# A change to a kernel

A Trainium2 kernel in raw Bass. Each change is traced through the code before it is run; then its result is given, and at the end why.

## The inputs

From the reference program:

~~~python
kernel_name = 'mk_audio_tower_d1_tok_aud1d768_r4_1e7425'
~~~

The reference program's inputs, by name, type and shape:

~~~text
x: float32 [32, 40000]
L0_tok_mel_filters: float32 [40, 51]
L0_tok_dct: float32 [13, 40]
L0_tok_w_proj: float32 [13, 192]
L0_tok_b_proj: float32 [192]
L0_attn_norm1_w: float32 [192]
L0_attn_norm2_w: float32 [192]
L0_attn_wq: float32 [192, 512]
L0_attn_wk: float32 [192, 512]
L0_attn_wv: float32 [192, 192]
L0_attn_wo: float32 [192, 192]
L0_attn_bo: float32 [192]
L0_attn_u_param: float32 [8, 64]
L0_attn_v_param: float32 [8, 64]
L0_attn_w_pos: float32 [8, 64, 32]
L0_attn_w1: float32 [192, 384]
L0_attn_b1: float32 [384]
L0_attn_w2: float32 [384, 192]
L0_attn_b2: float32 [192]
L0_ffn_gate_weight: float32 [16, 192]
L0_ffn_Wg: float32 [16, 768, 192]
L0_ffn_Wu: float32 [16, 768, 192]
L0_ffn_Wd: float32 [16, 192, 768]
L0_ffn_Ws_g: float32 [384, 192]
L0_ffn_Ws_u: float32 [384, 192]
L0_ffn_Ws_d: float32 [192, 384]
~~~

## The kernel

This version passes the check below. Parts that the changes do not touch are left out, as marked.

~~~python
import math
from contextlib import ExitStack
import numpy as np
import concourse.bass as bass
from concourse import mybir
F32 = mybir.dt.float32
F32R = mybir.dt.float32r
ALU = mybir.AluOpType
ACT = mybir.ActivationFunctionType
AX_X = mybir.AxisListType.X
BATCH, AUDIO = 32, 40000
FRAME_LEN, FRAME_STEP = 100, 160
FRAMES = 1 + (AUDIO - FRAME_LEN) // FRAME_STEP
BINS = FRAME_LEN // 2 + 1
MELS, MFCC, D = 40, 13, 192
# ... lines 16 to 18 left out
DFF = 2 * D
# ... lines 20 to 32 left out
NDE = ND + 1
# ... lines 34 to 38 left out
SCALE = 1.0 / math.sqrt(DK)
# ... lines 40 to 69 left out
def tower(nc, w, sh, hx_d, bias_d, h1_d, xs_d, xnT_d, scT_d, sem, n_batch=BATCH):
# ... lines 71 to 75 left out
    with ctx:
# ... lines 77 to 88 left out
        n1w = sb("n1w", [128, 2])
        n2w = sb("n2w", [128, 2])
        b1 = sb("b1", [128, DFF // 128])
# ... lines 92 to 111 left out
        hsp = sb("hsp", [128, 2, 2, FRAMES], F32R)
# ... lines 113 to 137 left out
        gT = sb("gT", [128, DFF // 128, FRAMES])
# ... lines 139 to 151 left out
        tps = pb("tps", [128, 512])
# ... lines 153 to 161 left out
        t_hi = sem("t_hi")
        c_hi = sem("c_hi")
        fr_ld = sem("fr_ld")
        t_mm = sem("t_mm")
        t_ev = sem("t_ev")
        t_ch = sem("t_ch")
        hx_st = sem("hx_st")
        q_mm = sem("q_mm")
# ... lines 170 to 185 left out
        c_mm = sem("c_mm")
        c_ev = sem("c_ev")
# ... lines 188 to 197 left out
        T_USES, C_USES, D_USES, Q_USES = 4, 5, 3, 16
        T_CHAIN, C_CHAIN, D_CHAIN = 13, 6, 8
        QK_SLOT = {0: 0, 2: 1, 4: 2, 6: 3}
        QK_USE = [0, 4, 9, 13]
# ... lines 202 to 204 left out
        R_USE = [2, 3, 7, 8, 11, 12, 14, 15]
# ... lines 206 to 210 left out
        def q_freed(eng, b, use):
            wait(eng, q_ev[use % 2], 2 * (Q_USES // 2 * b + use // 2))
        def q_count(b, use):
            return 2 * (Q_USES // 2 * b + use // 2 + 1)
        def q_evacuated(eng, b, use):
            wait(eng, q_ev[use % 2], q_count(b, use))
        def folded(i, k):
            return (tps, cps)[i][:, k * 128:(k + 1) * 128].rearrange("q (p n) -> q p n", n=N_POS)
# ... lines 219 to 232 left out
        def bank2(ps, n, rows):
            return ps[0:rows, 0:2 * n].rearrange("p (t n) -> p t n", t=2)
        block = ctx.enter_context(nc.Block())
        @block.sync
        def _(sp):
# ... lines 238 to 248 left out
            loads = [
# ... lines 250 to 255 left out
                (n1w[:], w["n1w"]), (n2w[:], w["n2w"]), (b1[:], w["b1"]),
# ... lines 257 to 278 left out
            def body(bt, bq, bb_, bc, bd):
                if bb_ is None and bc is not None:
                    load_shared()
                for s in range(SLOTS):
                    if bt is not None and s == 0:
                        if not isinstance(bt, int) or bt > 0:
                            sp.wait_ge(t_mm, T_USES * bt - 3)
                            load_frames(bt)
                    if bb_ is not None and s + 2 < HEADS:
                        load_bias(bb_, s + 2)
                    br, pair = biases(s, bq, bb_)
# ... lines 290 to 303 left out
                    if bb_ is not None and s == 5:
                        apart(sp, READY, (hx_st, 32 * (bb_ + 1)), (c_xb, bb_))
                        sprayed(sp, hxl[:], hx_d[bass.ds(bb_ * FRAMES, FRAMES), :].rearrange("(t p) n -> p t n", p=TP), hxl_ld)
# ... lines 307 to 322 left out
        def _(pool):
# ... lines 324 to 332 left out
            pool.wait_ge(z_set, 7)
            def vz_copy(b, i):
                apart(pool, READY, (q_ev[0], q_count(b, V_USE[0])), (q_ev[1], q_count(b, V_USE[1])),
                      (pv_mm, HEADS * (b - 1) + 4 * i + 4))
                g.tensor_copy(vz[:, :, QUAD * i:QUAD * i + QUAD, 0:DV], vtmp[:, :, i * KD:(i + 1) * KD].rearrange("p t (h n) -> p t h n", h=4)).then_inc(vz_in, 1)
            def body(bt, bq, bb_, bc, bd):
                for s in range(SLOTS):
                    if bc is not None and s == 0:
                        apart(pool, READY, (r_inv, bc + 1), (inv_mm, bc))
                        g.tensor_copy(rinv_w[:].rearrange("p t h n -> p (t h) n"),
                                      rinv[:].rearrange("p t (h n) -> p (t h) n", n=1).to_broadcast([TP, NT * HEADS, VC])).then_inc(r_wide, 1)
                    if bd is not None and s == 0:
                        apart(pool, READY, (d_ch, D_CHAIN * bd + D_CHAIN))
                        g.tensor_copy(xs[:, :, D:256], xs[:, :, 128:D]).then_inc(x_dup, 1)
                    if bb_ is not None and s == 1:
                        vz_copy(bb_, 1)
                    if bc is not None and s == 1:
                        pool.wait_ge(hxl_ld, 32 * (bc + 1))
                        g.tensor_tensor(hxl[:], hxl[:], bb[:], ALU.add).then_inc(c_hb, 1)
                    if bc is not None and s == 3:
                        pool.wait_ge(c_ch, C_CHAIN * bc + 3)
                        g.tensor_tensor(c_y[:], c_v[:], power[:, 0:NT], ALU.pow).then_inc(c_ch, 1)
                    if bc is not None and s == 4:
                        apart(pool, READY, (c_ch, C_CHAIN * bc + C_CHAIN))
                        g.tensor_tensor(xb[:], x1[:], hxl[:, :, 0:D], ALU.add).then_inc(c_xb, 1)
                    if bc is not None and s == 7:
                        pool.wait_ge(d_ch, D_CHAIN * bc + 5)
                        g.tensor_tensor(d_y[:], d_v[:], power[:, 0:NT], ALU.pow).then_inc(d_ch, 1)
                    if bd is not None and s == 4:
                        pool.wait_ge(d_ev, D_USES * bd + 3)
                        g.dma_start(scT_d[:, bass.ds(bd * FRAMES, FRAMES)], scT[:]).then_inc(scT_st, 16)
                    if bt is not None and s == 5:
                        pool.wait_ge(t_ch, T_CHAIN * bt + 8)
                        g.tensor_tensor(t_y[:], t_v[:], power[:], ALU.pow).then_inc(t_ch, 1)
                    if bq is not None and s == 5:
                        vz_copy(bq, 0)
            rounds(pool, body)
            pool.wait_ge(scT_st, 16 * n_batch)
        @block.scalar
        def _(act):
            a = nc.scalar
            a.preload_act_table_set(EXP_SET)
            act.wait_ge(w_ld, W_LOADS)
            act.wait_ge(z_set, 7)
            for k in range(2):
                a.activation(wsp[:, 2 * k, 0:ALL_COLS], wraw[:, k], ACT.Copy).then_inc(w_hi, 1)
            act.wait_ge(fold_mm, 1)
            for k in range(2):
                for i in range(2):
                    a.activation(pos_cols(slice(0, 128), 2 * k, i), folded(i, k), ACT.Copy).then_inc(w_hi, 1)
            def shared_high():
                act.wait_ge(sh.ld, 16 * 8)
                for i in range(2):
                    a.activation(sh.wsp[:, i, 0], sh.wraw[:, i, 0], ACT.Copy).then_inc(sh.w_hi, 1)
                    a.activation(sh.wsp[:, i, 2], sh.wraw[:, i, 1], ACT.Copy).then_inc(sh.w_hi, 1)
                act.wait_ge(sh.x_ld[0], 48)
                for k in range(2):
                    a.activation(sh.xsp[:, 0, 0, k], sh.xraw[:, 0, k], ACT.Copy).then_inc(sh.x_hi, 1)
            def body(bt, bq, bb_, bc, bd):
                if bc is None and bd is not None:
                    shared_high()
                for s in range(SLOTS):
                    if bt is not None and s == 4 or bc is not None and s == 6:
                        tables_stale = True
                    else:
                        tables_stale = False
                    if bq is not None and s - 1 in QK_SLOT:
                        p = QK_SLOT[s - 1]
                        act.wait_ge(q_mm, Q_USES * bq + QK_USE[p] + 1)
                        ps = bank2(qps[QK_USE[p] % 2], FRAMES, 128)
                        wait(act, s_mm, HEADS * (bq - 1) + 2 * p + 2)
                        a.activation(qu[:, p], ps[:, 0], ACT.Identity, bias=ucol[:, p:p + 1]).then_inc(q_ev[QK_USE[p] % 2], 1)
                        a.activation(kk[:, p], ps[:, 1], ACT.Copy).then_inc(q_ev[QK_USE[p] % 2], 1)
                    if bc is not None and s == 1:
                        act.wait_ge(inv_mm, bc + 1)
                        wait(act, ot_ev, bc)
                        a.activation(inv_b[:], tps[:, 0:NK * FRAMES].rearrange("p (k n) -> p k n", k=NK), ACT.Copy).then_inc(inv_ev, 1)
                    br, pair = biases(s, bq, bb_)
                    if br is not None:
                        for h in (2 * pair, 2 * pair + 1):
# ... lines 413 to 418 stand in the diff
                        act.wait_ge(d_mm, D_USES * bd + 2)
                        a.activation(sige[:], cps[0:TP, 0:NT * EXPERTS].rearrange("p (t n) -> p t n", t=NT), ACT.Exp, scale=-1.0).then_inc(d_ev, 1)
                    if bb_ is not None:
                        n = HEADS * bb_ + s
                        for t in range(NT):
                            act.wait_ge(s_add, 2 * n + t + 1)
                            if t == 0:
                                wait(act, pt_mm, n - 1)
                                if s == 0:
                                    wait(act, r_inv, bb_)
                            a.activation(prob[:, s % 2, t], ssb[:, s % 2, t], ACT.Exp, bias=mx[:, s % 2, t:t + 1],
                                         scale=-1.0, accum_out=rs[:, t, s:s + 1]).then_inc(p_exp, 1)
                    if bt is not None and s == 1:
                        act.wait_ge(t_mm, T_USES * bt + 1)
                        a.activation(sq[:], tps[0:2 * BINS, 0:FRAMES], ACT.Square).then_inc(t_ev, 1)
                    if bc is not None and s == 3:
                        b0 = C_CHAIN * bc
                        act.wait_ge(c_ev, C_USES * bc + 1)
                        a.activation(junk[:], x1[:, 0], ACT.Square, accum_out=ss[:, 0:1]).then_inc(c_ch, 1)
                        act.wait_ge(c_ch, b0 + 1)
                        a.activation(junk[:], x1[:, 1], ACT.Square, accum_out=ss[:, 1:2]).then_inc(c_ch, 1)
                    if bt is not None and s == 3:
                        act.wait_ge(t_mm, T_USES * bt + 2)
                        a.activation(logmel[0:MELS], tps[0:MELS, 0:FRAMES], ACT.Ln, bias=tiny[:, 0:1]).then_inc(t_ev, 1)
                    if bc is not None and s == 4:
                        act.wait_ge(c_mm, C_USES * bc + 2)
                        ps = bank2(cps, FRAMES, 128)
                        for k in range(2):
                            a.activation(h2sp[:, 0, k], ps[:, k], ACT.Copy, scale=n2w[:, k:k + 1]).then_inc(c_hi, 1)
                    if bt is not None and s == 4:
                        act.wait_ge(t_mm, T_USES * bt + 3)
                        wait(act, hx_st, 32 * bt)
                        a.activation(hx[:, :, 0:D], bank2(tps, D, TP), ACT.Copy).then_inc(t_ev, 1)
                    if bc is not None and s == 5:
                        act.wait_ge(c_mm, C_USES * bc + 3)
# ... lines 454 to 461 stand in the diff
                            act.wait_ge(q_mm, Q_USES * bq + QK_USE[-1] + 1)
                        ps = bank2(tps, FRAMES, 128)
                        for k in range(2):
                            a.activation(hsp[:, 0, k], ps[:, k], ACT.Copy, scale=n1w[:, k:k + 1]).then_inc(t_hi, 1)
            rounds(act, body)
        @block.vector
        def _(dve):
            v = nc.vector
            dve.wait_ge(w_ld, W_LOADS)
            dve.wait_ge(z_set, 7)
            v.tensor_copy(bz[:], braw[:]).then_inc(ini, 1)
            for k, half in ((0, slice(0, 128)), (1, slice(64, 128))):
                dve.wait_ge(w_hi, k + 1)
                v.tensor_tensor(wsp[half, 1 + k, 0:ALL_COLS], wraw[half, k], wsp[half, 2 * k, 0:ALL_COLS].bitcast(F32), ALU.subtract).then_inc(ini, 1)
            dve.wait_ge(fold_mm, 1)
            v.tensor_copy(cq[:], qps[0][:, 0:PAIRS]).then_inc(ini, 1)
            v.tensor_copy(wmel[0:MELS], qps[1][0:MELS, 0:D]).then_inc(ini, 1)
            dve.wait_ge(w_hi, 6)
            for k, half in ((0, slice(0, 128)), (1, slice(64, 128))):
                for i in range(2):
                    v.tensor_tensor(pos_cols(half, 1 + k, i), folded(i, k)[half], pos_cols(half, 2 * k, i).bitcast(F32), ALU.subtract).then_inc(ini, 1)
            def pt_copy(b, h):
                if b is not None:
                    n = HEADS * b + h
                    dve.wait_ge(pt_mm, n + 1)
                    wait(dve, pv_mm, HEADS * b + h - h % QUAD)
                    v.tensor_copy(ptsb[:, h % QUAD], ptps[:]).then_inc(pt_ev, 1)
            def shared_low():
                for i in range(2):
                    for k, half in ((0, slice(0, 128)), (1, slice(64, 128))):
                        dve.wait_ge(sh.w_hi, 2 * i + k + 1)
                        v.tensor_tensor(sh.wsp[half, i, 1 + k], sh.wraw[half, i, k], sh.wsp[half, i, 2 * k].bitcast(F32), ALU.subtract).then_inc(sh.w_lo, 1)
                for k in range(2):
                    dve.wait_ge(sh.x_hi, k + 1)
                    v.tensor_tensor(sh.xsp[:, 0, 1, k], sh.xraw[:, 0, k], sh.xsp[:, 0, 0, k].bitcast(F32), ALU.subtract).then_inc(sh.x_lo, 1)
            def body(bt, bq, bb_, bc, bd):
                if bc is None and bd is not None:
                    shared_low()
                for s in range(SLOTS):
                    if bb_ is not None:
                        n = HEADS * bb_ + s
                        apart(dve, READY, (s_mm, n + 1), (bsk_ld[s % 4], 32 * (2 * bb_ + s // 4 + 1)),
                              (p_exp, 2 * (n - 1)))
                        for t in range(NT):
                            v.tensor_tensor_reduce(out=ssb[:, s % 2, t], in0=sps[s % 2][:, t], in1=bsk[:, s % 4, t],
                                                   scale=-SCALE, scalar=3.0e38, op0=ALU.add, op1=ALU.min,
                                                   accum_out=mx[:, s % 2, t:t + 1]).then_inc(s_add, 1)
                    if bc is not None and s == 0:
                        dve.wait_ge(p_exp, 2 * HEADS * (bc + 1))
                        wait(dve, r_wide, bc)
                        v.reciprocal(rinv[:].rearrange("p t h -> p (t h)"), rs[:].rearrange("p t h -> p (t h)")).then_inc(r_inv, 1)
                    if bc is not None and s == 3:
                        dve.wait_ge(c_mm, C_USES * bc + 1)
                        dve.wait_ge(c_hb, bc + 1)
                        v.tensor_tensor(x1[:], bank2(cps, D, TP), hxl[:, :, D:2 * D], ALU.add).then_inc(c_ev, 1)
                    if bd is not None and s == 1:
                        dve.wait_ge(d_mm, D_USES * bd + 1)
                        wait(dve, c_st, 80 * bd)
                        v.tensor_copy(xnT[:], bank2(cps, FRAMES, KD)).then_inc(d_ev, 1)
                    if bq is not None and s in QW_SLOT:
                        use = QW_USE[QW_SLOT[s]]
                        done = 4 * bq + 2 * QW_SLOT[s]
                        halves = slice(0, 64), slice(64, 128)
                        dve.wait_ge(q_mm, Q_USES * bq + use + 1)
                        for i in range(2):
                            p = 2 * QW_SLOT[s] + i
                            v.tensor_scalar(qw[halves[i], i], qps[use % 2][halves[i], 0:FRAMES], cq[halves[i], p:p + 1], None, ALU.add).then_inc(qw_hi, 1)
                        for i in range(2):
                            p = 2 * QW_SLOT[s] + i
                            dve.wait_ge(qw_hi, done + i + 1)
                            v.scalar_tensor_tensor(out=qw[halves[1 - i], i], in0=qps[use % 2][halves[i], 0:FRAMES], scalar=cq[halves[i], p:p + 1],
                                                   in1=qw[halves[i], i].bitcast(F32), op0=ALU.add, op1=ALU.subtract).then_inc(q_ev[use % 2], 1)
                    if bc is not None and s == 7:
                        dve.wait_ge(c_mm, C_USES * bc + 5)
                        dve.wait_ge(c_xb, bc + 1)
                        wait(dve, c_st, 80 * bc)
                        v.tensor_tensor(h1[:], bank2(cps, D, TP), xb[:], ALU.add).then_inc(c_ev, 1)
                    if s == 0:
# ... lines 540 to 545 stand in the diff
                        for t in range(NT):
                            v.bn_stats(c_stats[:, t], h1[:, t]).then_inc(d_ch, 1)
                        apart(dve, READY, (d_ch, b0 + 2))
                        for t in range(NT):
                            v.bn_aggr(c_mv[:, t], c_stats[:, t]).then_inc(d_ch, 1)
                        dve.wait_ge(d_ch, b0 + 4)
                        v.tensor_scalar(d_v[:], c_mv[:, :, 1], EPS, None, ALU.add).then_inc(d_ch, 1)
                    if bd is not None and s == 0:
                        b0 = D_CHAIN * bd
                        dve.wait_ge(d_ch, b0 + 6)
                        for t in range(NT):
                            v.tensor_scalar(xs[:, t, 0:D], h1[:, t], c_mv[:, t, 0:1], d_y[:, t:t + 1], ALU.subtract, ALU.mult).then_inc(d_ch, 1)
                    if bq is not None and s == 3:
                        for t in range(NT):
                            dve.wait_ge(q_mm, Q_USES * bq + V_USE[t] + 1)
                            if t == 0:
                                wait(dve, vz_in, 2 * bq)
                            v.tensor_copy(vtmp[:, t], qps[V_USE[t] % 2][0:TP, 0:D]).then_inc(q_ev[V_USE[t] % 2], 2)
                    if bc is not None and s == 1:
                        dve.wait_ge(pv_mm, HEADS * (bc + 1))
                        wait(dve, c_mm, C_USES * (bc - 1) + 1)
                        dve.wait_ge(inv_ev, bc + 1)
                        v.tensor_tensor(otsb[:], otps[:], inv_b[:], ALU.mult).then_inc(ot_ev, 1)
                    if bd is not None and s == 2:
                        dve.wait_ge(d_ev, D_USES * bd + 2)
                        v.tensor_scalar(sige[:], sige[:], 1.0, None, ALU.add).then_inc(c_sg, 1)
                        dve.wait_ge(c_sg, 2 * bd + 1)
                        v.reciprocal(xs[:, :, 256:SROW], sige[:]).then_inc(c_sg, 1)
                    if bc is not None and s == 3:
                        dve.wait_ge(c_ch, C_CHAIN * bc + 2)
                        v.tensor_scalar(c_v[:], ss[:], 1.0 / D, EPS, ALU.mult, ALU.add).then_inc(c_ch, 1)
                    if bd is not None and s == 3:
                        dve.wait_ge(d_mm, D_USES * bd + 3)
                        wait(dve, scT_st, 16 * bd)
                        v.tensor_copy(scT[:], cps[0:EXPERTS, 0:FRAMES]).then_inc(d_ev, 1)
                    if bc is not None and s == 3:
                        dve.wait_ge(c_ch, C_CHAIN * bc + 4)
                        for t in range(NT):
                            v.tensor_scalar(h2n[:, t, 0:D], x1[:, t], c_y[:, t:t + 1], None, ALU.mult)
                            v.tensor_scalar(h2n[:, t, D:256], x1[:, t, 128:D], c_y[:, t:t + 1], None, ALU.mult).then_inc(c_ch, 1)
                    if bc is not None and s == 4:
                        ps = bank2(cps, FRAMES, 128)
                        dve.wait_ge(c_hi, 2 * (bc + 1))
                        for k in range(2):
                            ins = v.scalar_tensor_tensor(out=h2sp[:, 1, k], in0=ps[:, k], scalar=n2w[:, k:k + 1], in1=h2sp[:, 0, k].bitcast(F32),
                                                         op0=ALU.mult, op1=ALU.subtract)
                        ins.then_inc(c_ev, 1)
                    if bt is not None and s == 5:
                        b0 = T_CHAIN * bt
                        dve.wait_ge(t_ev, T_USES * bt + 3)
                        for t in range(NT):
                            v.bn_stats(t_stats[:, t], hx[:, t, 0:D]).then_inc(t_ch, 1)
                        apart(dve, READY, (t_ch, b0 + 2))
                        for t in range(NT):
                            v.bn_aggr(t_mv[:, t], t_stats[:, t]).then_inc(t_ch, 1)
                        dve.wait_ge(t_ch, b0 + 4)
                        v.tensor_scalar(t_v[:, 0:NT], t_mv[:, :, 1], EPS, None, ALU.add).then_inc(t_ch, 1)
                        dve.wait_ge(t_ch, b0 + 5)
                        v.reciprocal(t_inv[:], t_v[:, 0:NT]).then_inc(t_ch, 1)
                        dve.wait_ge(t_ch, b0 + 6)
                        v.tensor_tensor(t_inv[:], t_inv[:], t_mv[:, :, 1], ALU.mult).then_inc(t_ch, 1)
                        dve.wait_ge(t_ch, b0 + 7)
                        v.tensor_scalar(t_v[:, NT:2 * NT], t_inv[:], EPS, None, ALU.add).then_inc(t_ch, 1)
                    if bt is not None and s == 6:
                        b0 = T_CHAIN * bt
                        wait(dve, hx_st, 32 * bt)
                        dve.wait_ge(t_ch, b0 + 9)
                        for t in range(NT):
                            v.tensor_scalar(hx[:, t, D:2 * D], hx[:, t, 0:D], t_mv[:, t, 0:1], t_y[:, t:t + 1], ALU.subtract, ALU.mult).then_inc(t_ch, 1)
                    if bt is not None and s == 6:
                        b0 = T_CHAIN * bt
                        for t in range(NT):
# ... lines 618 to 630 stand in the diff
            m = nc.tensor.matmul
            pe.wait_ge(w_ld, W_LOADS)
            for p in range(PAIRS):
                for k in range(2):
                    for i in range(2):
                        rows = slice(64 * i, 64 * i + 64)
                        m(folded(i, k)[:, p], wqT[rows, p, k * 128:(k + 1) * 128], wpz[rows, p, 0, i], start=True, stop=True)
            m(qps[1][0:MELS, 0:D], dct[:], wproj[:], start=True, stop=True)
            for p in range(PAIRS):
                ins = m(qps[0][:, p:p + 1], wpz[:, p].rearrange("d r i n -> d (r i n)"), vcol[:, p:p + 1], start=True, stop=True)
            ins.then_inc(fold_mm, 1)
            pe.wait_ge(ini, 9)
            pe.wait_ge(z_set, 7)
            def transposes(ps, src, s):
                rows = ps.shape[0]
                for k in range(NK):
                    for t in range(NT):
                        ins = nc.tensor.transpose(ps[:, k, t * TP:(t + 1) * TP], src[:, t, k * rows:(k + 1) * rows], ident[0:TP, 0:TP])
                ins.then_inc(s, 1)
            def natural(ps, lhsT, rhs, s):
                nk = rhs.shape[1]
                for t in range(NT):
                    for k in range(nk):
                        ins = m(ps[:, t], lhsT[:, k, t * TP:(t + 1) * TP], rhs[:, k], start=k == 0, stop=k == nk - 1)
                ins.then_inc(s, 1)
            def pair_scores(b, p):
                q_evacuated(pe, b, QK_USE[p])
                wait(pe, s_add, 2 * (HEADS * b + 2 * p))
                for t in range(NT):
                    for i in range(2):
                        rows = slice(64 * i, 64 * i + 64)
                        ins = m(sps[i][:, t], qu[rows, p, t * TP:(t + 1) * TP], kk[rows, p], start=True, stop=True)
                        if t == NT - 1:
                            ins.then_inc(s_mm, 1)
            def probs_T(b, h):
                if b is not None:
                    n = HEADS * b + h
                    pe.wait_ge(p_exp, 2 * n + 2)
                    wait(pe, pt_ev, n)
                    for j in range(NT):
                        for t in range(NT):
                            ins = nc.tensor.transpose(ptps[:, j, t * TP:(t + 1) * TP], prob[:, h % 2, t, j * TP:(j + 1) * TP], ident[0:TP, 0:TP])
                    ins.then_inc(pt_mm, 1)
            def row_inverses(bq, b):
                if b is not None:
                    pe.wait_ge(r_wide, b + 1)
                    if bq is not None:
                        pe.wait_ge(t_ev, T_USES * (bq + 1))
                    wait(pe, inv_ev, b)
                    for k in range(NK):
                        for t in range(NT):
                            each = rinv_w[:, t, QUAD * k:QUAD * k + QUAD].rearrange("p h n -> p (h n)")
                            ins = nc.tensor.transpose(tps[:, k * FRAMES + t * TP:k * FRAMES + (t + 1) * TP], each, ident[0:TP, 0:TP])
                    ins.then_inc(inv_mm, 1)
            def quad_values(b, k):
                if b is not None:
                    pe.wait_ge(vz_in, 2 * b + 1 + k)
                    if k == 0:
                        wait(pe, ot_ev, b)
                    pe.wait_ge(pt_ev, HEADS * b + QUAD * (k + 1))
                    for j in range(NT):
                        for i in range(QUAD):
                            ins = m(otps[VC * i:VC * i + VC, k], vz[:, j, QUAD * k + i], ptsb[:, i, j], start=j == 0, stop=j == NT - 1)
                            if j == NT - 1:
                                ins.then_inc(pv_mm, 1)
            def qk(b, p):
                q_freed(pe, b, QK_USE[p])
                if p == 0:
                    pe.wait_ge(t_ev, T_USES * (b + 1))
                ps = bank2(qps[QK_USE[p] % 2], FRAMES, 128)
                for i in range(2):
                    col = i * HEADS * DK + p * 128
                    for k, (wk, xp, xk) in enumerate(PARTS):
                        ins = m(ps[:, i], wsp[:, wk, col:col + 128], hsp[:, xp, xk], start=k == 0, stop=k == len(PARTS) - 1)
                ins.then_inc(q_mm, 1)
            def body(bt, bq, bb_, bc, bd):
                for s in range(SLOTS):
                    if bq is not None and s in QW_SLOT:
                        use = QW_USE[QW_SLOT[s]]
                        q_freed(pe, bq, use)
                        col = ALL_COLS + 128 * QW_SLOT[s]
                        for k, (wk, xp, xk) in enumerate(PARTS):
                            ins = m(qps[use % 2][:, 0:FRAMES], wsp[:, wk, col:col + 128], hsp[:, xp, xk], start=k == 0, stop=k == len(PARTS) - 1)
                        ins.then_inc(q_mm, 1)
                    if bb_ is not None and s % 2 == 0:
                        pair_scores(bb_, s // 2)
                    br, pair = biases(s, bq, bb_)
                    if br is not None:
                        for h in (2 * pair, 2 * pair + 1):
# ... lines 720 to 722 left out
                            ps = bank2(qps[R_USE[h] % 2], NDE, TP)
                            for t in range(NT):
                                ins = m(ps[:, t], qw[:, pair % 2, t * TP:(t + 1) * TP], bz[:, h % 2], start=True, stop=True)
                            ins.then_inc(q_mm, 1)
                    if s == 0:
                        probs_T(bc, HEADS - 1)
                    if s > 0:
                        probs_T(bb_, s - 1)
# ... lines 731 to 734 left out
                    if bd is not None and s == 0:
                        pe.wait_ge(d_ch, D_CHAIN * bd + D_CHAIN)
                        pe.wait_ge(c_ev, C_USES * bd + 5)
                        transposes(bank2(cps, FRAMES, KD), xs[:, :, 0:D], d_mm)
                    if s == 0:
                        row_inverses(bq, bc)
                    if bt is not None and s == 1:
                        wait(pe, t_ev, T_USES * bt)
# ... lines 743 to 745 left out
                        m(tps[0:2 * BINS, 0:FRAMES], dft[:], frames[:], start=True, stop=True).then_inc(t_mm, 1)
# ... lines 747 to 749 left out
                    if bt is not None and s == 2:
                        pe.wait_ge(t_ev, T_USES * bt + 1)
                        m(tps[0:MELS, 0:FRAMES], mel[:], sq[:], start=True, stop=True).then_inc(t_mm, 1)
                    if bq is not None and s == 2:
                        qk(bq, 1)
                    if bc is not None and s == 2:
# ... lines 756 to 758 left out
                        natural(bank2(cps, D, TP), otsb, wo, c_mm)
                    if bq is not None and s == 3:
                        for t in range(NT):
                            q_freed(pe, bq, V_USE[t])
                            for k, (wk, xp, xk) in enumerate(PARTS):
                                ins = m(qps[V_USE[t] % 2][0:TP, 0:D], hsp[:, xp, xk, t * TP:(t + 1) * TP], wsp[:, wk, slice(*COLS["wv"])], start=k == 0, stop=k == len(PARTS) - 1)
                            ins.then_inc(q_mm, 1)
                    if bd is not None and s == 3:
                        pe.wait_ge(c_sg, 2 * bd + 2)
                        if bc is not None:
                            pe.wait_ge(c_ev, C_USES * bc + 1)
# ... lines 770 to 772 left out
                    if bt is not None and s == 4:
                        pe.wait_ge(t_ev, T_USES * bt + 2)
                        ps = bank2(tps, D, TP)
                        for t in range(NT):
                            ins = m(ps[:, t], logmel[:, t * TP:(t + 1) * TP], wmel[:], start=True, stop=True)
                        ins.then_inc(t_mm, 1)
                    if bc is not None and s == 4:
# ... lines 780 to 782 left out
                        pe.wait_ge(c_ev, C_USES * bc + 1)
                        transposes(bank2(cps, FRAMES, 128), h2n, c_mm)
                    if bq is not None and s == 4:
                        qk(bq, 2)
                    if s == 4:
                        quad_values(bb_, 0)
                    if bc is not None and s == 5:
                        pe.wait_ge(c_ev, C_USES * bc + 2)
                        ps = bank2(cps, FRAMES, 128)
                        for j in range(DFF // 128):
                            col = COLS["w1"][0] + j * 128
                            if j == 2 and bt is not None:
                                pe.wait_ge(t_ev, T_USES * bt + 3)
                            for k, (wk, xp, xk) in enumerate(PARTS):
                                ins = m(ps[:, j] if j < 2 else tps[:, 0:FRAMES], wsp[:, wk, col:col + 128], h2sp[:, xp, xk], start=k == 0, stop=k == len(PARTS) - 1)
                            if j > 0:
                                ins.then_inc(c_mm, 1)
                    if bq is not None and s == 6:
                        qk(bq, 3)
                    if bc is not None and s == 6:
                        pe.wait_ge(c_ev, C_USES * bc + 4)
                        natural(bank2(cps, D, TP), gT, w2, c_mm)
                    if bt is not None and s == 7:
                        pe.wait_ge(t_ch, T_CHAIN * bt + T_CHAIN)
                        pe.wait_ge(t_ev, T_USES * bt + 3)
                        transposes(bank2(tps, FRAMES, 128), h1n, t_mm)
# ... lines 809 to 845 left out
def feed_forward(nc, w, sh, h1_d, xnT_d, scT_d, xs_d, idx_d, out_d, sem, n_exp=EXPERTS):
# ... lines 847 to 855 left out
    HALF = CAPACITY // 2
    HT = HALF // TP
    with ctx:
        ident = sb("ident", [128, 128])
        before = sb("before", [128, 128])
# ... lines 861 to 901 left out
        tps = tp[:, 0:HALF].rearrange("p (t n) -> p t n", n=TP)
# ... lines 903 to 920 left out
        t_hi = sem("e_t_hi")
# ... lines 922 to 929 left out
        t_mm = sem("e_t_mm")
        t_ev = sem("e_t_ev")
# ... lines 932 to 995 left out
                    for dst, src in ((before[:], w["before"]), (ident[:], w["ident"]), (iota[:], w["iota"]), (row[:], w["row"]), (tile[:], w["tile"])):
# ... lines 997 to 1017 left out
        def _(pool):
            g = nc.gpsimd
            last = pool.to_reg(TOKENS - 1)
            def gather(e):
                apart(pool, (c_ld, 80), (ig_ld, 16 * (e + 1)), (t_mm, TR * e), (sc_ev, e))
# ... lines 1023 to 1038 left out
        def _(act):
            a = nc.scalar
            def high(c, par):
                act.wait_ge(x_ld[par], 24 * (c - par) + 48)
                wait(act, s_h_ev, MS * (c - 1))
                for k in range(2):
                    a.activation(s_xsp[:, par, 0, k], s_xraw[:, par, k], ACT.Copy).then_inc(x_hi, 1)
            def weights_high(e):
                act.wait_ge(wgu_ld, 96 * (e + 1))
                wait(act, gu_mm, 2 * UNITS * e)
                for i in range(2):
                    a.activation(wsp[:, i, 0], wraw[:, i, 0], ACT.Copy).then_inc(w_hi, 1)
                    a.activation(wsp[:, i, 2], wraw[:, i, 1], ACT.Copy).then_inc(w_hi, 1)
            def rows_high(e, j):
                act.wait_ge(t_mm, TR * e + j + 1)
                k, half = j % 2, j // 2
                a.activation(xsp[:, 0, k, half * HALF:(half + 1) * HALF], tps.rearrange("p t n -> p (t n)"), ACT.Copy).then_inc(t_hi, 1)
# ... lines 1056 to 1083 left out
        def _(dve):
# ... lines 1085 to 1101 left out
            def gated(c, par, m):
# ... lines 1103 to 1106 left out
                v.tensor_tensor(s_hT[:, m], sg[:, (MS * par + m) % 2], ups[(MS * par + m) % 2][:], ALU.mult).then_inc(s_h_ev, 1)
            def low(c, par):
                for k in range(2):
                    dve.wait_ge(x_hi, 2 * c + k + 1)
                    v.tensor_tensor(s_xsp[:, par, 1, k], s_xraw[:, par, k], s_xsp[:, par, 0, k].bitcast(F32), ALU.subtract).then_inc(x_lo, 1)
# ... lines 1112 to 1117 left out
            def one_hots(e, step):
# ... lines 1119 to 1127 left out
                if step == 2:
                    dve.wait_ge(hot, HOT * e + 2)
                    v.tensor_scalar(val[:, :, 0], flat, row[:, 0:1], None, ALU.mult).then_inc(hot, 1)
                if step == 3:
                    v.tensor_tensor(val[:, :, 1], flat, tile[:].rearrange("p (a n) -> p a n", n=1).to_broadcast([TP, BLOCKS * SPLIT, LO]), ALU.mult).then_inc(hot, 1)
            def list_out(e):
# ... lines 1134 to 1143 left out
                v.scalar_tensor_tensor(out=lsti[:], in0=both[:, LO:2 * LO], scalar=float(TP), in1=both[:, 0:LO], op0=ALU.mult, op1=ALU.add).then_inc(l_ev, 1)
            def rows_in(e, j):
                dve.wait_ge(t_mm, TR * e + j + 1)
                k, half = j % 2, j // 2
                dve.wait_ge(t_hi, TR * e + j + 1)
                part = slice(half * HALF, (half + 1) * HALF)
                v.tensor_tensor(xsp[:, 1, k, part], tps.rearrange("p t n -> p (t n)"), xsp[:, 0, k, part].bitcast(F32), ALU.subtract).then_inc(t_ev, 1)
            def weights_low(e, j):
# ... lines 1152 to 1154 left out
                v.tensor_tensor(wsp[half, i, 1 + k], wraw[half, i, k], wsp[half, i, 2 * k].bitcast(F32), ALU.subtract).then_inc(w_lo, 1)
# ... lines 1156 to 1159 left out
            def route(c, place):
                t = thr[:].bitcast(F32)
                half = BLOCKS // 2
                if c == SEARCH:
# ... lines 1164 to 1168 left out
                    if place == 2:
                        dve.wait_ge(r_mm, 1)
                        v.tensor_scalar(need[:], kps, -1.0, float(CAPACITY), ALU.mult, ALU.add).then_inc(r_ch, 1)
# ... lines 1172 to 1174 left out
                if c == SEARCH + 1:
                    if place == 0:
                        dve.wait_ge(r_mm, 2)
                        v.tensor_tensor(need[:], need[:], kps, ALU.subtract).then_inc(r_ch, 1)
                        dve.wait_ge(r_ch, 5)
                        v.scalar_tensor_tensor(out=eq, in0=run, scalar=need[:], in1=eq, op0=ALU.is_le, op1=ALU.mult).then_inc(r_ch, 1)
# ... lines 1181 to 1186 left out
                if c == SEARCH + 2:
                    if place == 0:
# ... lines 1189 to 1191 left out
                        v.scalar_tensor_tensor(out=run, in0=run, scalar=off[:], in1=hit, op0=ALU.add, op1=ALU.mult).then_inc(r_ch, 1)
# ... lines 1193 to 1257 left out
            def body(e, more, lists):
                for n in range(UNITS):
# ... lines 1260 to 1263 left out
                    v.tensor_tensor(hT[:, m, half * HALF:(half + 1) * HALF], sg[:, n % 2], ups[n % 2][:], ALU.mult).then_inc(h_ev, 1)
                    if lists and n >= UNITS - 2 * HOT and n % 2 == 0:
                        one_hots(e + 2, (n - UNITS + 2 * HOT) // 2)
                for j in range(DN):
# ... lines 1268 to 1274 left out
                    for i in range(2):
                        t = 2 * j + i
                        ins = v.tensor_scalar(y[:, t], dps[j % 2][:, i], gsc[:, t:t + 1], None, ALU.mult)
# ... lines 1278 to 1285 left out
        def _(pe):
# ... lines 1287 to 1300 left out
            def rows_T(e, j):
# ... lines 1302 to 1304 left out
                wait(pe, t_ev, TR * e + j)
                for t in range(HT):
                    ins = nc.tensor.transpose(tps[:, t], xg[:, half * HT + t, k * 128:(k + 1) * 128], ident[0:TP, 0:TP])
                ins.then_inc(t_mm, 1)
# ... lines 1309 to 1334 left out
            def chunk(c, par):
                pe.wait_ge(x_lo, 2 * (c + 1))
                search = not isinstance(c, int) or c < SEARCH
                for m in range(MS):
                    n = MS * c + m
                    b = (MS * par + m) % 2
                    for i, (ps, s) in enumerate(((gps[b], s_g_ev), (ups[b], s_h_ev))):
                        wait(pe, s, n - 1)
                        for k, (wk, xp, xk) in enumerate(PARTS):
                            ins = m_(ps[:], s_wsp[:, i, wk, m * 128:(m + 1) * 128], s_xsp[:, par, xp, xk], start=k == 0, stop=k == 4)
# ... lines 1345 to 1367 left out
            def body(e, more, lists):
                pe.wait_ge(w_lo, WSP * (e + 1))
                pe.wait_ge(t_ev, TR * (e + 1))
                for n in range(UNITS):
                    m, half = n % ME, n // ME
                    for i, (ps, s) in enumerate(((gps, g_ev), (ups, h_ev))):
                        wait(pe, s, UNITS * e + n - 1)
                        for k, (wk, xp, xk) in enumerate(PARTS):
                            ins = m_(ps[n % 2][:], wsp[:, i, wk, m * 128:(m + 1) * 128], xsp[:, xp, xk, half * HALF:(half + 1) * HALF], start=k == 0, stop=k == 4)
# ... lines 1377 to 1417 left out
def layout(i):
    a, f, t = "L0_attn_", "L0_ffn_", "L0_tok_"
    framed = i["x"][:, :FRAMES * FRAME_STEP].reshape(BATCH, FRAMES, FRAME_STEP)[:, :, :FRAME_LEN]
    return {
# ... lines 1422 to 1427 left out
        "n1w": np.stack([i[a + "norm1_w"][:128], np.tile(i[a + "norm1_w"][128:], 2)], 1), "n2w": np.stack([i[a + "norm2_w"][:128], np.tile(i[a + "norm2_w"][128:], 2)], 1),
        "b1": i[a + "b1"].reshape(DFF // 128, 128).T,
# ... lines 1430 to 1446 left out
~~~

## The check

Each version is built for the chip and then run in the instruction-level simulator with its race detector on. The run must end, and the outputs must be finite and agree with the reference within bounds. A version can fail by a data race, a semaphore race, a deadlock, NaN or inf, wrong values, a read of memory that it has not written, or a refusal by the build. The simulator fills memory that was never written with NaN and refuses most reads of bytes that still belong to an earlier tile.

## Change 1, to the kernel above

~~~diff
--- before.py
+++ after.py
@@ -413,6 +413,9 @@
                             act.wait_ge(q_mm, Q_USES * br + R_USE[h] + 1)
                             wait(act, r_st[h % 2], 32 * (4 * br + h // 2))
                             a.activation(rsb[:, h % 2], bank2(qps[R_USE[h] % 2], NDE, TP)[:, :, 0:ND], ACT.Copy).then_inc(q_ev[R_USE[h] % 2], 2)
+                    if bc is not None and s == 6:
+                        act.wait_ge(c_mm, C_USES * bc + 4)
+                        a.activation(gT[:, 2], tps[:, 0:FRAMES], ACT.Gelu, bias=b1[:, 2:3]).then_inc(c_ev, 1)
                     if tables_stale:
                         a.preload_act_table_set(EXP_SET)
                     if bd is not None and s == 2:
@@ -454,8 +457,6 @@
                         ps = bank2(cps, FRAMES, 128)
                         a.activation(gT[:, 0], ps[:, 0], ACT.Gelu, bias=b1[:, 0:1])
                         a.activation(gT[:, 1], ps[:, 1], ACT.Gelu, bias=b1[:, 1:2]).then_inc(c_ev, 1)
-                        act.wait_ge(c_mm, C_USES * bc + 4)
-                        a.activation(gT[:, 2], tps[:, 0:FRAMES], ACT.Gelu, bias=b1[:, 2:3]).then_inc(c_ev, 1)
                     if bt is not None and s == 7:
                         act.wait_ge(t_mm, T_USES * bt + 4)
                         if bq is not None:
@@ -540,6 +541,13 @@
                         pt_copy(bc, HEADS - 1)
                     if s > 0:
                         pt_copy(bb_, s - 1)
+                    if bt is not None and s == 7:
+                        ps = bank2(tps, FRAMES, 128)
+                        for k in range(2):
+                            dve.wait_ge(t_hi, 2 * bt + k + 1)
+                            ins = v.scalar_tensor_tensor(out=hsp[:, 1, k], in0=ps[:, k], scalar=n1w[:, k:k + 1], in1=hsp[:, 0, k].bitcast(F32),
+                                                         op0=ALU.mult, op1=ALU.subtract)
+                        ins.then_inc(t_ev, 1)
                     if bc is not None and s == 7:
                         b0 = D_CHAIN * bc
                         dve.wait_ge(c_ev, C_USES * bc + 5)
@@ -618,13 +626,6 @@
                             dve.wait_ge(t_ch, b0 + 10 + t)
                             v.tensor_scalar(h1n[:, t, 0:D], hx[:, t, D:2 * D], t_y[:, NT + t:NT + t + 1], None, ALU.mult)
                             v.tensor_scalar(h1n[:, t, D:256], hx[:, t, D + 128:2 * D], t_y[:, NT + t:NT + t + 1], None, ALU.mult).then_inc(t_ch, 1)
-                    if bt is not None and s == 7:
-                        ps = bank2(tps, FRAMES, 128)
-                        dve.wait_ge(t_hi, 2 * (bt + 1))
-                        for k in range(2):
-                            ins = v.scalar_tensor_tensor(out=hsp[:, 1, k], in0=ps[:, k], scalar=n1w[:, k:k + 1], in1=hsp[:, 0, k].bitcast(F32),
-                                                         op0=ALU.mult, op1=ALU.subtract)
-                        ins.then_inc(t_ev, 1)
             rounds(dve, body)
         @block.tensor
         def _(pe):
~~~

### Trace

1. The hunks in order.
 - ACT, added at `bc`, `s == 6`, before the `tables_stale` preload: wait `c_mm` at `C_USES * bc + 4`, Gelu from `tps` into `gT[:, 2]`, `c_ev` +1.
 - ACT, removed: the same two statements from the end of `s == 5`.
 - DVE, added at `bt`, `s == 7`, after `pt_copy`: `hsp[:, 1, k]` from `tps`, `n1w` and `hsp[:, 0, k]`. The wait is now per `k`, `t_hi` at `2 * bt + k + 1`; `t_ev` +1 after the loop.
 - DVE, removed: the same block from the end of the slot, with its single wait `2 * (bt + 1)`.

2. Is the Gelu's count still right? `c_mm` in round bc: `natural` at s 2 gives 1, `transposes` at s 4 gives 2, j=1 gives 3, j=2 gives 4, `natural` at s 6 gives 5. Waiting for 5*bc+4 means the j=2 group into `tps` is done: for bc=0 it is 4, for bc=10 it is 54, for bc=31 it is 159. `c_ev` runs x1 (1), h2sp (2), gT 0/1 (3), gT 2 (4), h1 (5). Each later value still depends on the earlier: h1 needs `c_mm` 5, which PE raises only after `pe.wait_ge(c_ev, C_USES * bc + 4)`. The counts close.

3. Can the later Gelu let `tps` be overwritten? The next PE write to `tps` is `transposes(bank2(tps, FRAMES, 128), h1n, t_mm)` at s 7, and with bt None it is `row_inverses` at the next s 0. On the PE queue both stand behind the s 6 wait for `c_ev` 4, which the Gelu itself supplies. No DVE read of `tps` stands before `t_hi` of s 7. For `gT[:, 2]`, the previous reader is `natural` with count 5*(bc-1)+5, below 5*bc+4, so that overwrite is ordered too.

4. Does the move leave an activation table wrong, or a cycle? After the Gelus of s 5, ACT has at s 6 only the bias copies before the moved Gelu, then `a.preload_act_table_set(EXP_SET)`, then the Exp of s 6. The Trainium skill says Copy is in every set. PE needs `c_ev` 4 at s 6 only after its bias groups, `pair_scores(bb_, 3)` and `probs_T(bb_, 5)`; ACT needs from PE before the Gelu only the j=2 group and those bias groups. No cycle here.

5. Can the DVE block in its earlier place deadlock? `t_hi` comes from ACT at s 7, after `t_mm` 4*bt+4. PE's transposes need `t_ch` 13*bt+13, which DVE finishes in s 6, and `t_ev` 3. ACT's Exp at s 7 needs `s_add`, which DVE gives at the top of s 7; `pt_copy(bb_, 6)` also stands before the block. What moves behind it is the bn_stats chain on `h1`, whose consumers are Pool's pow at s 7 and the next round's `xs`. Neither feeds `t_hi`. On the printed lines it does not hang.

6. Are the operands and the old `hsp[:, 1]` safe? ACT waits `q_mm` at `QK_USE[-1] + 1` before writing `hsp[:, 0]`, so the last `qk` of bq has read `hsp`; DVE follows through `t_hi`. `hsp[:, 0, k]` for k=0 is complete at 2*bt+1, for k=1 at 2*bt+2. As SBUF data this is ordered. The instruction has one PSUM tensor input and one in SBUF, which is legal.

7. What did the single wait also order? ACT issues
`a.activation(hsp[:, 0, k], ps[:, k], ACT.Copy, scale=n1w[:, k:k + 1]).then_inc(t_hi, 1)` for k=0 and 1 back to back. FRAMES = 1 + 39900 // 160 = 250. `bank2(tps, FRAMES, 128)` is columns 0:500 of `tps = pb("tps", [128, 512])`: at 4 bytes, 2000 bytes, all within one 2 KiB bank on all 128 partitions. Hence `ps[:, 0]` and `ps[:, 1]` lie in the same bank and quadrants.

8. Trip bt=0: ACT finishes k=0, `t_hi` = 1, and goes on to k=1, reading columns 250:500. DVE's wait for 1 is met and it reads columns 0:250 of the same bank. Does anything hold DVE until `t_hi` = 2? Only its second trip waits for that. Does anything hold ACT's k=1 behind DVE? ACT has no wait between its two copies. At bt=10 the values are 21 and 22, at bt=31 they are 63 and 64, with the same gap.

9. Is read against read harmless? The Trainium skill's PSUM page says that two engines on one bank and quadrant collide even for a ScalarE read with a VectorE read and at disjoint columns, and that colliding readers mostly get wrong data. Under the old wait for `2 * (bt + 1)` both ACT reads were complete before DVE's first. DVE could be late because of its own work, but no semaphore makes it so.

10. Forecast: the Gelu move holds, and the DVE move by itself holds. The split wait leaves ACT's second read of `tps` and DVE's first read of the same bank unordered in every round with bt. That should be reported as a PSUM bank conflict, ahead of any effect on values.

Verdict before the run: it fails with a data race (chance of passing: 10 in 100).

### Result

The version failed with a data race.

~~~text
PsumBankConflict: PSUM bank conflict (core 0): DVE READ(ps_tps) and the earlier Activation READ(ps_tps) both use PSUM bank 6, partitions 0-31, and nothing orders them: the earlier instruction is Activation instruction #11 and engine DVE is only synchronized with Activation instructions through #10.
Prior Instruction I-1057 : ACT Activation out=[dt.float32r@sb_hsp_set+250:[[1000, 128], [1, 250]]] in=[dt.float32@ps_tps_set+250:[[512, 128], [1, 250]], 0, dt.float32@sb_n1w_set+1:[[2, 128], [1, 1]], 0] func=ActivationFunctionType.Copy  update:S[t_hi]++1
Current Instruction I-1911 : DVE TensorScalarPtr wait:S[t_hi]>=1 out=[dt.float32r@sb_hsp_set+500:[[1000, 128], [1, 250]]] in=[dt.float32@ps_tps_set:[[512, 128], [1, 250]], dt.float32@sb_n1w_set:[[2, 128], [1, 1]], dt.float32@sb_hsp_set:[[1000, 128], [1, 250]]] op0=AluOpType.mult reverse0=False op1=AluOpType.subtract reverse1=False apply_transpose=False is_tensor_scalar_addr=False is_scalar_tensor_tensor=True is_tensor_tensor_scan=False negate_second_output=False 
~~~

## Trying a fix

Steps 7 to 9 found this fault. I-1057 is ACT's k=1 copy, Activation #11, reading ps_tps+250; I-1911 is DVE's k=0 read, admitted by t_hi>=1, which covers Activation only through #10. The repair restores the full count before the loop, keeping the block's earlier place.

~~~diff
--- before.py
+++ after.py
@@ -544,6 +544,6 @@
                     if bt is not None and s == 7:
                         ps = bank2(tps, FRAMES, 128)
+                        dve.wait_ge(t_hi, 2 * (bt + 1))
                         for k in range(2):
-                            dve.wait_ge(t_hi, 2 * bt + k + 1)
                             ins = v.scalar_tensor_tensor(out=hsp[:, 1, k], in0=ps[:, k], scalar=n1w[:, k:k + 1], in1=hsp[:, 0, k].bitcast(F32),
                                                          op0=ALU.mult, op1=ALU.subtract)
~~~

Waiting for 2 * (bt + 1) puts both ACT reads of the bank before DVE's first. No count changes: t_hi still gains 2 and t_ev 1 at this point. ACT's second copy needs nothing from the moved DVE block, so no cycle appears. The remaining risk is a fault hidden in the Gelu move, but its c_mm 4 and c_ev 4 waits close on the printed lines. Chance of passing: 94 in 100.

The patched version passed the check.

The run confirms that one wait for both ACT copies removes the conflict, and that both moves pass together in the simulator (the patched version was not run on a chip). Neither move was tested alone. The patch cures the fault and keeps the Gelu at `s == 6` and the DVE block in its early place. It gives up the wait per `k`, and with it the overlap of DVE's first read with ACT's second copy.

## Why change 1 failed

The deciding rule comes from the Trainium skill's PSUM page: two engines on one bank and quadrant collide even as two reads and at disjoint columns. In the passing kernel the single `dve.wait_ge(t_hi, 2 * (bt + 1))` ahead of the loop protected these lines. A chip would be harmed whenever the two reads overlap (this kernel on a chip: not run).

The trace in hindsight. Steps 7 to 9 hold and decided it: one bank for both halves, no wait between ACT's copies, and a collision that counts for two reads at disjoint columns.

Steps 4 and 5 argued that neither move makes a cycle, though `biases` and `rounds` are left out. The patched version keeps both moves and ran to its end in the simulator, which bears that out for the two together. The trace named no second fault, and the run showed none.

To carry over. When one wait for a whole group is split into a wait per part, check whether the parts share a PSUM bank and quadrant: data order per part is not enough, since ScalarE and VectorE reads of that bank collide even at disjoint columns.
